# A change to a kernel

A Trainium2 kernel in raw Bass. Each change is traced through the code before it is run; then its result is given, and at the end why.

## The inputs

From the reference program:

~~~python
kernel_name = 'mk_conv_attn_hybrid_d2_conv_nchw512_r4_a742fb'
~~~

The reference program's inputs, by name, type and shape:

~~~text
x: float32 [4, 128, 16, 16]
L0_conv_gn_g: float32 [128]
L0_conv_gn_b: float32 [128]
L0_conv_pin_w: float32 [128, 128]
L0_conv_pin_b: float32 [128]
L0_conv_ln1_g: float32 [128]
L0_conv_ln1_b: float32 [128]
L0_conv_vproj_w: float32 [128, 128]
L0_conv_vproj_b: float32 [128]
L0_conv_mvp_w: float32 [128, 128]
L0_conv_mvp_b: float32 [128]
L0_conv_soff_w: float32 [128, 128]
L0_conv_soff_b: float32 [128]
L0_conv_attw_w: float32 [128, 64]
L0_conv_attw_b: float32 [64]
L0_conv_mop_w: float32 [128, 128]
L0_conv_mop_b: float32 [128]
L0_conv_dout_w: float32 [128, 128]
L0_conv_dout_b: float32 [128]
L0_conv_ln3_g: float32 [128]
L0_conv_ln3_b: float32 [128]
L0_conv_geglu_w: float32 [128, 1024]
L0_conv_geglu_b: float32 [1024]
L0_conv_dense_w: float32 [512, 128]
L0_conv_dense_b: float32 [128]
L0_conv_pout_w: float32 [128, 128]
L0_conv_pout_b: float32 [128]
L1_attn_wq: float32 [128, 128]
L1_attn_wk: float32 [128, 128]
L1_attn_wv: float32 [128, 128]
L1_attn_wproj: float32 [128, 128]
L1_ffn_gate_weight: float32 [16, 128]
L1_ffn_w1: float32 [16, 512, 128]
L1_ffn_w2: float32 [16, 128, 512]
~~~

## The kernel

This version passes the check below. Parts that the changes do not touch are left out, as marked.

~~~python
from contextlib import ExitStack
import concourse.bass as bass
from concourse import mybir
ALU = mybir.AluOpType
ACT = mybir.ActivationFunctionType
AX_X = mybir.AxisListType.X
F32 = mybir.dt.float32
BF16 = mybir.dt.bfloat16
F32R = mybir.dt.float32r
U32 = mybir.dt.uint32
I32 = mybir.dt.int32
P = 128
B, C, HW = 4, 128, 256
T = B * HW
TILES = T // P
HALF = T // 2
NH, DH, NP = 8, 16, 8
HP = NH * NP
GROUPS = 8
NK = 3
PARTS = 3
AH, AD = 8, 16
HROWS = 64
SPLIT = 3 * AD
PAIRS = AH // 2
E, TOPK, F = 16, 2, 512
FT = F // P
GE = 4
EPS = 1e-5
ROUND = 1.5 * 2 ** 23
def columns(**widths):
    at, where = 0, {}
    for name, n in widths.items():
        where[name] = (at, at + n)
        at += n
    return where, at
WAT, WTOTAL = columns(pin=C, vprojT=C, mvp=C, mopT=C, dout=C, soff=2 * HP, attw=HP,
                      geglu=2 * GE * P, denseT=GE * P, pout=C, wq=AH * HROWS, wk=AH * HROWS, wv=C, wproj=C, gate=E)
VAT, VTOTAL = columns(gn_g=1, gn_b=1, ln1_g=1, ln1_b=1, vproj_b=1, mop_b=1,
                      ln3_g=1, ln3_b=1, geglu_b=2 * GE, dense_b=1)
RAT, RTOTAL = columns(mvp_b=C, soff_b=2 * HP, attw_b=HP, pin_b=C, dout_b=C, pout_b=C)
def build(nc, x, weights, vectors, rows, w1_t, w2_t, out):
    with ExitStack() as ctx:
        def sb(name, shape, dt=F32):
            return ctx.enter_context(nc.sbuf_tensor(name, shape, dt))
        def sem(name):
            return ctx.enter_context(nc.semaphore(name))
        ps = ctx.enter_context(nc.psum_tensor("ps", [P, 8, 512], F32))
# ... lines 49 to 62 left out
        zero_c = sb("zero_c", [P, E])
        shift_c = sb("shift_c", [P, NK])
        row_groups = sb("row_groups", [P, 2, 4])
        row_group = sb("row_group", [P, 4])
# ... lines 67 to 78 left out
        def W(name):
            a, b = WAT[name]
            return w_sb[:, a:b]
        def V(name, j=0):
            a, _ = VAT[name]
            return v_sb[:, a + j:a + j + 1]
        def R(name):
            a, b = RAT[name]
            return r_sb[:, a:b]
        def tok(name):
            return sb(name, [P, TILES, C])
# ... lines 90 to 94 left out
        msda_c = xn
        t1_k = tok("t1_k")
        t1_c = sb("t1_c", [P, T])
        hn = q_c
# ... lines 99 to 102 left out
        o_c = xn
        x2_k = t1_k
        z2 = q_c
        x2_c = t1_c
# ... lines 107 to 126 left out
        b_dp = sb("b_dp", [P, P])
        proj = sb("proj", [P, TILES, 3 * HP])
        hat_x = sb("hat_x", [P, TILES, HP])
        lmax = sb("lmax", [P, TILES * NH])
        lsum = sb("lsum", [P, TILES * NH])
        aw = sb("aw", [P, TILES * NH, NP])
        y_pos = sb("y_pos", [P, TILES, HP])
        y_half = sb("y_half", [P, TILES, HP])
        pair = sb("pair", [P, TILES, HP])
        pair_sq = sb("pair_sq", [P, TILES, HP])
        terms = sb("terms", [P, TILES, NH, 4, NP], BF16)
        y_rest = sb("y_rest", [P, TILES, HP])
        hat_y = sb("hat_y", [P, NK, TILES, HP])
        wk3 = sb("wk3", [P, TILES, HP, NK])
        terms_t = sb("terms_t", [P, 2, T], BF16)
        n_val = B * NH * NK * DH
        hot_words = 2 * NP * HALF // 2
        hot = arena[:, 0:hot_words].bitcast(BF16).rearrange("r (u p b q) -> r u p b q", u=2, p=NP, b=B)
        val_p = [arena[:, hot_words + i * n_val // 2:hot_words + (i + 1) * n_val // 2].bitcast(BF16).rearrange(
            "r (b h k d) -> r b h k d", b=B, h=NH, k=NK) for i in range(PARTS)]
        at_r = hot_words + PARTS * n_val // 2
        val_r = arena[:, at_r:at_r + n_val].rearrange("r (b h k d) -> r b h k d", b=B, h=NH, k=NK)
        prod = hat_y[:, :, :, :].rearrange("q k t r -> q (k t r)").rearrange(
            "q (s b n d) -> q s b n d", s=2, b=2, d=DH)
        msda = sb("msda", [P, TILES, NH, DH])
# ... lines 152 to 159 left out
        prob_t = wk3[:, :, :, :].rearrange("q t n k -> q (t n k)")[:, 0:2 * 2 * HW].rearrange(
            "k (s c) -> k s c", s=2)
        o_raw = proj[:, :, :].rearrange("q t n -> q (t n)")[:, 0:2 * HW]
        inv_sum = sb("inv_sum", [P, 2, AH])
        o_tok = msda
        lg = sb("lg", [P, TILES, E])
        top = sb("top", [P, TILES, 8])
        top_i = sb("top_i", [P, TILES, 8], U32)
        top_f = sb("top_f", [P, TILES, TOPK])
        oh1 = sb("oh1", [P, TILES, E])
        oh2 = sb("oh2", [P, TILES, E])
        chosen = sb("chosen", [P, TILES, E])
        chosen_b = pair_sq[:, :, :].rearrange("t a b -> t (a b)").bitcast(BF16).rearrange(
            "t (a e) -> t a e", a=TILES)
        chosen_t = pair[:, :, :].rearrange("e a b -> e (a b)").bitcast(BF16)
        gap = sb("gap", [P, TILES])
        e2 = sb("e2", [P, TILES])
        e2p = sb("e2p", [P, TILES])
        rw1 = sb("rw1", [P, TILES])
        rw2 = sb("rw2", [P, TILES])
        route = sb("route", [P, TILES, E])
        route_t = terms[0:E, :, :, :, :].rearrange("e t h c p -> e (t h c p)").bitcast(F32)
        cnt = sb("cnt", [P, E])
        inv_cnt = sb("inv_cnt", [P, E])
        z2_h = nrm[:, :, :].rearrange("c t k -> c (t k)")
        z2_l = t0_k[:, :, :].rearrange("c t k -> c (t k)")
        silu_junk = y_half[:, :, :].bitcast(BF16).rearrange("f a b -> f (a b)")
        h_sum = sb("h_sum", [P, E, FT])
        h_mean = sb("h_mean", [P, 2, FT])
        h_col = sb("h_col", [P, 2, FT, E])
        y_mean = sb("y_mean", [E, P])
        def sems(names):
            return [sem(n) for n in names.split()]
        ld_x = [sem(f"ld_x{b}") for b in range(B)]
        ld_v, ld_r, ld_wa, ld_wb, ld_wc, ld_w2 = sems("ld_v ld_r ld_wa ld_wb ld_wc ld_w2")
        ld_w1 = sems("ld_w1_even ld_w1_odd")
        stored, pool_step, dve_step, consts, sel_ready, dve_consts = sems(
            "stored pool_step dve_step consts sel_ready dve_consts")
        bias_ready, = sems("bias_ready")
        gn_moments, gn_grouped, gn_varied, gn_stded, xn_ready = sems(
            "gn_moments gn_grouped gn_varied gn_stded xn_ready")
        pin_mm, t0_ready, fuse_mm, fuse_ready = sems("pin_mm t0_ready fuse_mm fuse_ready")
        lns = {n: {k: sem(f"{n}_{k}") for k in ("var", "std", "rstd", "norm", "turned", "out")}
               for n in ("ln1", "ln3", "lna", "lnf")}
        proj_mm, proj_ready, val_mm, val_ready, val_p0, val_r1, val_p1 = sems(
            "proj_mm proj_ready val_mm val_ready val_p0 val_r1 val_p1")
        y_halved, pair_ready, sq_ready, logit_sub, logit_exp, x_sided, hat_x_ready, rest_ready, y_sided, hat_y_ready = sems(
            "y_halved pair_ready sq_ready logit_sub logit_exp x_sided hat_x_ready rest_ready y_sided hat_y_ready")
        terms_ready, terms_mm, terms_t_ready, wk3_ready = sems("terms_ready terms_mm terms_t_ready wk3_ready")
        dist_mm, hot_ready, g_ready, g_free, prod_free = sems("dist_mm hot_ready g_ready g_free prod_free")
        msda_mm, msda_c_ready, out_mm, t1_ready, t1_mm, t1_c_ready = sems(
            "msda_mm msda_c_ready out_mm t1_ready t1_mm t1_c_ready")
        gate_mm, lin_mm, gelu_ready, ff_ready, x1_mm, x1_ready = sems(
            "gate_mm lin_mm gelu_ready ff_ready x1_mm x1_ready")
        qk_mm, high_ready, qk_ready, v_mm, v_ready, v_zeroed, v_placed = sems(
            "qk_mm high_ready qk_ready v_mm v_ready v_zeroed v_placed")
        sc_mm, nmax_ready, nt_mm, nmax_t_ready, st_mm, prob_ready, pv_mm = sems(
            "sc_mm nmax_ready nt_mm nmax_t_ready st_mm prob_ready pv_mm")
        o_raw_ready, turn_mm = sems("o_raw_ready turn_mm")
        inv_ready, o_ready, ot_mm, o_c_ready, ap_mm, x2_ready, x2_mm, x2_c_ready = sems(
            "inv_ready o_ready ot_mm o_c_ready ap_mm x2_ready x2_mm x2_c_ready")
        lg_mm, gap_ready, e2_ready, route_ready, rt_mm, route_t_ready, cnt_mm = sems(
            "lg_mm gap_ready e2_ready route_ready rt_mm route_t_ready cnt_mm")
        z2_parted, w1h_ready, w1_parted, mb_mm, xm_ready, h_mm, h_used = sems(
            "z2_parted w1h_ready w1_parted mb_mm xm_ready h_mm h_used")
        hmean_ready, hcol_ready, y_mm, y_ready, moe_mm, y_out_ready = sems(
            "hmean_ready hcol_ready y_mm y_ready moe_mm y_out_ready")
        def half(t, h):
            return t[:, h * HALF:(h + 1) * HALF]
        def four(t, h):
            return t[:, 4 * h:4 * h + 4, :].rearrange("k t c -> k (t c)")
        def rows4(t):
            return t.unsqueeze(1).to_broadcast([P, 4, P])
        def proj_ps(h):
            return ps[:, 4 * h:4 * h + 2, :].rearrange("k a (t n) -> k (a t) n", t=2)[:, :, 0:3 * HP]
        def val_ps(b):
            return ps[:, (6, 7, 2, 3)[b], 0:NK * C]
        def psum4(bank):
            return ps[:, bank, :].rearrange("k (t c) -> k t c", t=4)
        HOT_CREDIT, G_CREDIT, FREE_CREDIT, H_CREDIT, Y_CREDIT, O_CREDIT = 2, 3, 2, 2 * FT, 2, 1
        block = ctx.enter_context(nc.Block())
        @block.sync
        def _(sp):
            a, b1 = WAT["mvp"][1], WAT["attw"][1]
            for b in range(B):
                sp.dma_start(x_sb[:, b * HW:(b + 1) * HW], x[b]).then_inc(ld_x[b], 16)
            sp.dma_start(v_sb[:, :], vectors).then_inc(ld_v, 16)
            sp.dma_start(w_sb[:, 0:a], weights[:, 0:a]).then_inc(ld_wa, 16)
            sp.dma_start(r_sb[:, :], rows.to_broadcast([P, RTOTAL])).then_inc(ld_r, 16)
            sp.dma_start(w_sb[:, a:b1], weights[:, a:b1]).then_inc(ld_wb, 16)
            sp.dma_start(w_sb[:, b1:], weights[:, b1:]).then_inc(ld_wc, 16)
            for n in range(2):
                sp.dma_start(w1_sb[:, n, :], w1_t[n]).then_inc(ld_w1[n], 16)
            sp.wait_ge(g_ready, 4 * NH + G_CREDIT)
            sp.dma_start(w2_sb, w2_t).then_inc(ld_w2, 16)
            with sp.Fori(0, E // 2 - 1) as i:
                for n in range(2):
                    sp.wait_ge(w1_parted, 2 * i + n + 1)
                    sp.dma_start(w1_sb[:, n, :], w1_t[bass.ds(2 * i + 2 + n, 1)].rearrange("e d f -> (e d) f")).then_inc(
                        ld_w1[n], 16)
            for h in range(2):
                sp.wait_ge(y_out_ready, h + 1)
                sp.dma_start(out[2 * h:2 * h + 2].rearrange("b c l -> c b l"),
                             half(y_out, h).rearrange("c (b l) -> c b l", b=2)).then_inc(stored, 16)
            sp.wait_ge(stored, 32)
        @block.gpsimd
        def _(pool):
            nc.gpsimd.memset(one_c[:, :], 1.0)
            nc.gpsimd.memset(ident[:, :], 0.0).then_inc(pool_step, 1)
            nc.gpsimd.memset(group_mean[:, :], GROUPS / C).then_inc(pool_step, 1)
            pool.wait_ge(pool_step, 2)
            gm = group_mean[:, :].rearrange("c (g i) -> c g i", g=GROUPS)
            per = C // GROUPS
            nc.gpsimd.affine_select(out=gm, in_=gm, compare_op=ALU.is_ge, fill=0.0, base=0,
                                    pattern=[[-per, GROUPS], [0, per]], channel_multiplier=1).then_inc(pool_step, 1)
            pool.wait_ge(pool_step, 3)
            nc.gpsimd.affine_select(out=gm, in_=gm, compare_op=ALU.is_ge, fill=0.0, base=per - 1,
                                    pattern=[[per, GROUPS], [0, per]], channel_multiplier=-1).then_inc(consts, 1)
            nc.gpsimd.affine_select(out=ident[:, :], in_=ident[:, :], compare_op=ALU.not_equal, fill=1.0,
                                    base=0, pattern=[[-1, P]], channel_multiplier=1).then_inc(consts, 1)
            nc.gpsimd.iota(row_i[:, :], pattern=[[0, 1]], base=0, channel_multiplier=1).then_inc(consts, 1)
            nc.gpsimd.iota(expert_i[:, :], pattern=[[1, E]], base=0, channel_multiplier=0).then_inc(consts, 1)
            nc.gpsimd.iota(own_i[:, :, :], pattern=[[1, E], [-1, E]], base=0, channel_multiplier=0).then_inc(consts, 1)
            nc.gpsimd.memset(terms[:, :, :, :, :], 0.0).then_inc(consts, 1)
            nc.gpsimd.affine_select(out=ident_less[:, :], in_=one_c[:, 0:1].to_broadcast([P, P]), compare_op=ALU.is_equal,
                                    fill=0.0, base=0, pattern=[[-1, P]], channel_multiplier=1).then_inc(pool_step, 1)
            pool.wait_ge(pool_step, 4)
            nc.gpsimd.memset(ident_less[:, P - 1:P], 0.0).then_inc(consts, 1)
            s3 = sel[:, :, :, :].rearrange("k h p j -> k (h p) j")
            nc.gpsimd.iota(s3, pattern=[[0, 4 * NP], [-2, P]], base=0, channel_multiplier=0,
                           allow_small_or_imprecise_dtypes=True).then_inc(sel_ready, 1)
            for k, (op, fill) in enumerate([(ALU.is_equal, 0.0), (ALU.not_equal, 1.0), (ALU.not_equal, 1.0)]):
                pool.wait_ge(sel_ready, k + 1)
                nc.gpsimd.affine_select(out=sel[:, :, :, :], in_=sel[:, :, :, :], compare_op=op, fill=fill, base=-NP * k,
                                        pattern=[[-32, 4], [-1, NP], [0, P]], channel_multiplier=1).then_inc(sel_ready, 1)
            def hat(out, at, k, spare, sided, ready, n):
                nc.gpsimd.tensor_scalar(out, at, 1.0 - k, 1.0, ALU.add, ALU.min)
                nc.gpsimd.tensor_scalar(spare, at, float(-k), 0.0, ALU.add, ALU.max).then_inc(sided, 1)
                pool.wait_ge(sided, n + 1)
                nc.gpsimd.tensor_tensor(out, out, spare, ALU.subtract).then_inc(ready, 1)
            pool.wait_ge(proj_ready, 4)
            hat(hat_x[:, :, :], proj[:, :, 0:HP], 0, hat_y[:, 0, :, :], x_sided, hat_x_ready, 0)
            pool.wait_ge(hat_x_ready, 1)
            pool.wait_ge(rest_ready, 1)
            for k in range(NK):
                hat(hat_y[:, k, :, :], y_rest[:, :, :], k, hat_y[:, k + 1, :, :] if k + 1 < NK else y_half[:, :, :],
                    y_sided, hat_y_ready, k)
                pool.wait_ge(hat_y_ready, k + 1)
            pool.wait_ge(x1_mm, TILES)
            for slot in range(2):
                nc.gpsimd.memset(v_wide[:, slot, :, :, :], 0.0).then_inc(v_zeroed, 1)
                pool.wait_ge(v_zeroed, slot + 1)
                for i in range(4):
                    nc.gpsimd.memset(v_wide[:, slot, :, i::4, 32 * i + AD:32 * i + AD + 1], 1.0)
            def place_values(b, slot):
                for i in range(4):
                    ins = nc.gpsimd.tensor_tensor(
                        v_wide[:, slot, :, i::4, 32 * i:32 * i + AD],
                        v_k[:, bass.ds(2 * b, 2), :].rearrange("k t (h d) -> k t h d", h=AH)[:, :, i::4, :],
                        one_c[:, 0:1].unsqueeze(2).unsqueeze(3).to_broadcast([P, 2, 2, AD]), ALU.mult)
                ins.then_inc(v_placed, 1)
            pool.wait_ge(v_ready, 2)
            place_values(0, 0)
            place_values(1, 1)
            with pool.Fori(1, B // 2) as i:
                for n in range(2):
                    pool.wait_ge(pv_mm, 2 * AH * i + AH * n - AH + FREE_CREDIT)
                    place_values(2 * i + n, n)
            nc.gpsimd.memset(chosen_b[:, :, :], 0.0).then_inc(pool_step, 1)
            for h in range(2):
                pool.wait_ge(lns["lnf"]["out"], h + 1)
                nc.gpsimd.tensor_copy(half(z2_h, h).bitcast(F32R), half(z2, h)).then_inc(z2_parted, 1)
            for h in range(2):
                pool.wait_ge(z2_parted, h + 1)
                nc.gpsimd.tensor_tensor(half(z2_l, h), half(z2, h), half(z2_h, h), ALU.subtract).then_inc(z2_parted, 1)
            with pool.Fori(0, E // 2) as i:
                for n in range(2):
                    pool.wait_ge(ld_w1[n], 16 * i + 16)
                    pool.wait_ge(h_mm, 2 * FT * i + FT * n + FT)
                    nc.gpsimd.tensor_tensor(w1_h[:, n, :], w1_sb[:, n, :],
                                            one_c[:, 0:1].to_broadcast([P, F]), ALU.mult).then_inc(w1h_ready, 1)
                    pool.wait_ge(w1h_ready, 2 * i + n + 1)
                    nc.gpsimd.tensor_tensor(w1_l[:, n, :], w1_sb[:, n, :], w1_h[:, n, :].bitcast(F32),
                                            ALU.subtract).then_inc(w1_parted, 1)
        CONSTS = 7
        VALUE_ORDER = (2, 3, 0, 1)
        @block.scalar
        def _(act):
            def ln_std_of(s, halves=(0, 1)):
                for h in halves:
                    act.wait_ge(s["var"], h + 1)
                    nc.scalar.activation(ln_std[:, 4 * h:4 * h + 4], ln_mv[:, 4 * h:4 * h + 4, 1], ACT.Sqrt,
                                         bias=eps_c[:, 0:1]).then_inc(s["std"], 1)
            def ln_out(s, bank, dst, gain=1.0, bias=0.0):
                for h in range(2):
                    act.wait_ge(s["turned"], 4 * (h + 1))
                    nc.scalar.activation(half(dst, h), ps[:, bank + h, :], ACT.Identity,
                                         scale=gain, bias=bias).then_inc(s["out"], 1)
            act.wait_ge(dve_consts, 1)
            act.wait_ge(gn_varied, 1)
            nc.scalar.activation(gn_std[:, :], gn_var[:, :], ACT.Sqrt, bias=eps_c[:, 0:1]).then_inc(gn_stded, 1)
            for h in range(2):
                ln_std_of(lns["ln1"], (h,))
                nc.scalar.activation(four(t0_k, h), ps[:, h, :], ACT.Copy).then_inc(t0_ready, 1)
            act.wait_ge(fuse_mm, 1)
            nc.scalar.activation(fused[:, :, :].rearrange("c n k -> c (n k)"), ps[:, 4, :], ACT.Copy).then_inc(fuse_ready, 1)
            act.wait_ge(fuse_mm, 2)
            nc.scalar.activation(w_dp[:, :, :].rearrange("c n k -> c (n k)"), ps[:, 5, :], ACT.Copy).then_inc(fuse_ready, 1)
            nc.scalar.activation(b_dp[:, :], ps[:, 6, 0:P], ACT.Copy).then_inc(fuse_ready, 1)
            act.wait_ge(ld_v, 16)
            ln_out(lns["ln1"], 2, q_c, V("ln1_g"), V("ln1_b"))
            for h in range(2):
                act.wait_ge(y_halved, h + 1)
                for j in range(2):
                    t = 4 * h + 2 * j
                    nc.scalar.activation(proj[:, t:t + 2, :], proj_ps(h)[:, 2 * j:2 * j + 2, :], ACT.Copy).then_inc(
                        proj_ready, 1)
            act.wait_ge(pair_ready, 1)
            nc.scalar.activation(pair_sq[:, :, :], pair[:, :, :], ACT.Square).then_inc(sq_ready, 1)
            def value_rows(s, b):
                return s[:, b, :, :, :].rearrange("r h k d -> r k h d")
            def first_part(n, b):
                act.wait_ge(val_mm, n + 1)
                nc.scalar.activation(value_rows(val_p[0], b), val_ps(b).rearrange("r (k h d) -> r k h d", k=NK, h=NH),
                                     ACT.Copy).then_inc(val_p0, 1)
            for n, b in enumerate(VALUE_ORDER[:3]):
                first_part(n, b)
            for g in range(2):
                act.wait_ge(terms_mm, TILES * (g + 1))
                nc.scalar.activation(terms_t[:, g, :], ps[:, g, :].bitcast(BF16), ACT.Copy).then_inc(terms_t_ready, 1)
            first_part(3, VALUE_ORDER[3])
            def one_hots(i, u, which=range(NP // 2)):
                act.wait_ge(g_ready, 4 * i + 2 * u + 1)
                for c in which:
                    act.wait_ge(dist_mm, 8 * i + 4 * u + c + 1)
                    nc.scalar.activation(hot[:, u, 2 * c:2 * c + 2, :, :],
                                         ps[:, 2 * (c % 2):2 * (c % 2) + 2, :].rearrange("r p (b q) -> r p b q", b=B),
                                         ACT.Relu, scale=-1.0, bias=one_less_sq[:, 0:1]).then_inc(hot_ready, 1)
            one_hots(0, 0, range(0, 2))
            act.wait_ge(val_r1, B)
            nc.scalar.activation(val_p[1], val_r, ACT.Copy).then_inc(val_p1, 1)
            one_hots(0, 0, range(2, 4))
            act.wait_ge(logit_sub, 1)
            nc.scalar.activation(aw[:, :, :], aw[:, :, :], ACT.Exp).then_inc(logit_exp, 1)
            with act.Fori(0, NH - 1) as i:
                one_hots(i, 1)
                one_hots(i + 1, 0)
            one_hots(NH - 1, 1)
            for h in range(2):
                act.wait_ge(msda_mm, 4 * (h + 1))
                nc.scalar.activation(half(msda_c, h), ps[:, h, :], ACT.Copy).then_inc(msda_c_ready, 1)
            ln_std_of(lns["ln3"])
            ln_out(lns["ln3"], 4, hn, V("ln3_g"), V("ln3_b"))
            n = 0
            for j in range(GE):
                for h in range(2):
                    act.wait_ge(gate_mm, n + 1)
                    if n >= 2:
                        act.wait_ge(ff_ready, n - 1)
                    nc.scalar.activation(gelu_g[:, n % 2, :], ps[:, n % 2, :], ACT.Gelu,
                                         bias=V("geglu_b", GE + j)).then_inc(gelu_ready, 1)
                    n += 1
            for h in range(2):
                act.wait_ge(t1_mm, 4 * (h + 1))
                nc.scalar.activation(half(t1_c, h), ps[:, 6 + h, :], ACT.Copy).then_inc(t1_c_ready, 1)
            ln_std_of(lns["lna"])
            ln_out(lns["lna"], 6, z1)
            def high_parts(b, slot, n):
                act.wait_ge(qk_mm, 4 * b + n + 1)
                q_or_k, pairs = n // 2, slice(2 * (n % 2), 2 * (n % 2) + 2)
                nc.scalar.activation(qkp[q_or_k][:, slot, pairs, :],
                                     ps[:, 6 + n % 2, :].rearrange("c (n t) -> c n t", n=2), ACT.Identity,
                                     scale=high_by[:, q_or_k:q_or_k + 1]).then_inc(high_ready, 1)
            def exp_scores(b, h):
                act.wait_ge(st_mm, AH * b + h + 1)
                act.wait_ge(pv_mm, AH * b + h + 1)
                nc.scalar.activation(prob_t[:, h % 2, :], ps[:, 2 + h % 2, :], ACT.Exp).then_inc(prob_ready, 1)
            def attend(b, slot, last):
                for h in range(AH):
                    exp_scores(b, h)
                    if h in (0, 1) and not last:
                        for n in (2 * h, 2 * h + 1):
                            high_parts(b + 1, 1 - slot, n)
                act.wait_ge(pv_mm, AH * b + AH + FREE_CREDIT)
                nc.scalar.activation(o_raw, ps[:, 4, :], ACT.Copy).then_inc(o_raw_ready, 1)
            act.wait_ge(dve_consts, 2)
            for n in range(4):
                high_parts(0, 0, n)
            for h in range(2):
                act.wait_ge(v_mm, 4 * (h + 1))
# ... lines 450 to 475 left out
        def _(dve):
            count = [0]
            def link(ins):
                count[0] += 1
                ins.then_inc(dve_step, 1)
                dve.wait_ge(dve_step, count[0])
            def ln_stats(s, src, h):
                for t in range(4 * h, 4 * h + 4):
                    ins = nc.vector.bn_stats(ln_st[:, t, :], src[:, t, :])
                link(ins)
                for t in range(4 * h, 4 * h + 4):
                    ins = nc.vector.bn_aggr(ln_mv[:, t, :], ln_st[:, t, :])
                ins.then_inc(s["var"], 1)
            def ln_apply(s, src):
                for h in range(2):
                    dve.wait_ge(s["std"], h + 1)
                    nc.vector.reciprocal(ln_rstd[:, 4 * h:4 * h + 4], ln_std[:, 4 * h:4 * h + 4]).then_inc(s["rstd"], 1)
                    dve.wait_ge(s["rstd"], h + 1)
                    dve.wait_ge(s["var"], h + 1)
                    for t in range(4 * h, 4 * h + 4):
                        nc.vector.tensor_scalar(nrm[:, t, :], src[:, t, :], ln_mv[:, t, 0:1], ln_rstd[:, t:t + 1],
                                                ALU.subtract, ALU.mult).then_inc(s["norm"], 1)
            nc.vector.memset(ones_mean[:, :], 1.0 / P)
            nc.vector.memset(zero_c[:, :], 0.0)
            for k in range(NK):
                nc.vector.memset(shift_c[:, k:k + 1], float(-k))
            nc.vector.memset(eps_c[:, :], EPS).then_inc(dve_consts, 1)
            for b in range(B):
# ... lines 504 to 509 left out
            link(nc.vector.tensor_tensor(gn_sq[:, :], gn_mv[:, :, 0], gn_mv[:, :, 0], ALU.mult))
            nc.vector.tensor_tensor(gn_mv[:, :, 1], gn_mv[:, :, 1], gn_sq[:, :], ALU.add).then_inc(gn_moments, 1)
            dve.wait_ge(gn_grouped, 1)
            link(nc.vector.tensor_copy(gn_g[:, :, :], ps[:, 7, 0:2 * B].rearrange("c (b m) -> c b m", b=B)))
# ... lines 514 to 523 left out
            link(nc.vector.tensor_tensor(gn_sq[:, :], gn_g[:, :, 0], gn_scale[:, :], ALU.mult))
            link(nc.vector.tensor_scalar(gn_shift[:, :], gn_sq[:, :], -1.0, V("gn_b"), ALU.mult, ALU.add))
            for b in range(B):
                cols = slice(b * HW, (b + 1) * HW)
                nc.vector.tensor_scalar(xn[:, cols], x_sb[:, cols], gn_scale[:, b:b + 1], gn_shift[:, b:b + 1],
                                        ALU.mult, ALU.add).then_inc(xn_ready, 1)
            dve.wait_ge(consts, CONSTS)
            nc.vector.tensor_copy(ident_b[:, :], ident[:, :])
# ... lines 532 to 534 left out
            link(nc.vector.tensor_tensor(one_less_sq[:, :], row_f[:, :], row_f[:, :], ALU.mult))
            nc.vector.tensor_scalar(one_less_sq[:, :], one_less_sq[:, :], -1.0, 1.0, ALU.mult, ALU.add)
            link(nc.vector.tensor_reduce(row_groups[:, :, :], ident[:, :].rearrange("p (u g i) -> p u g i", u=2, g=4),
                                         AX_X, ALU.add))
            link(nc.vector.tensor_tensor(row_group[:, :], row_groups[:, 0, :], row_groups[:, 1, :], ALU.add))
            for n, scale in enumerate((AD ** -0.5, 1.0)):
                low = row_group[:, n + 1:n + 2]
                nc.vector.tensor_scalar(raw_by[:, n:n + 1], low, scale, None, ALU.mult)
                nc.vector.tensor_scalar(high_by[:, n:n + 1], low, -2.0 * scale, scale, ALU.mult, ALU.add)
            nc.vector.tensor_copy(pick[:, :], ident[0:AH, 0:AH]).then_inc(dve_consts, 1)
            nc.vector.memset(gap[:, 0:1], 0.0).then_inc(hot_ready, HOT_CREDIT)
            nc.vector.memset(gap[:, 1:2], 0.0).then_inc(g_ready, G_CREDIT)
            nc.vector.memset(gap[:, 2:3], 0.0).then_inc(g_free, FREE_CREDIT)
            nc.vector.memset(gap[:, 3:4], 0.0).then_inc(prod_free, FREE_CREDIT)
            for h in range(2):
                dve.wait_ge(pin_mm, 4 * (h + 1))
                ln_stats(lns["ln1"], ps[:, 0:2, :].rearrange("k a (t c) -> k (a t) c", c=C), h)
            dve.wait_ge(t0_ready, 2)
            ln_apply(lns["ln1"], t0_k)
            for h in range(2):
                tiles = slice(4 * h, 4 * h + 4)
                dve.wait_ge(proj_mm, 4 * (h + 1))
                nc.vector.tensor_scalar(y_half[:, tiles, :], proj_ps(h)[:, :, HP:2 * HP], 0.5, (HW - 3) / 4,
                                        ALU.mult, ALU.add).then_inc(y_halved, 1)
            dve.wait_ge(y_halved, 2)
            link(nc.vector.tensor_scalar(y_half[:, :, :], y_half[:, :, :], 0.0, float(HW // 2 - 1), ALU.max, ALU.min))
            nc.vector.tensor_scalar(pair[:, :, :], y_half[:, :, :], ROUND, -ROUND, ALU.add, ALU.add).then_inc(pair_ready, 1)
            def by_head(t):
                return t[:, :, :].rearrange("q t (h p) -> q t h p", p=NP)
            dve.wait_ge(pair_ready, 1)
            link(nc.vector.tensor_tensor(terms[:, :, :, 1, :], by_head(pair), by_head(pair), ALU.mult))
            nc.vector.tensor_copy(terms[:, :, :, 0, :], by_head(pair))
            dve.wait_ge(sq_ready, 1)
            nc.vector.tensor_tensor(terms[:, :, :, 2, :], by_head(pair_sq), terms[:, :, :, 1, :],
                                    ALU.subtract).then_inc(terms_ready, 1)
            dve.wait_ge(proj_ready, 4)
            link(nc.vector.tensor_scalar(y_pos[:, :, :], proj[:, :, HP:2 * HP], 1.0, (HW - 1) / 2, ALU.mult, ALU.add))
            nc.vector.scalar_tensor_tensor(out=y_rest[:, :, :], in0=pair[:, :, :], scalar=-2.0, in1=y_pos[:, :, :],
                                           op0=ALU.mult, op1=ALU.add).then_inc(rest_ready, 1)
            for n, b in enumerate(VALUE_ORDER):
                dve.wait_ge(val_p0, n + 1)
                nc.vector.tensor_tensor(val_r[:, b, :, :, :].rearrange("r h k d -> r k h d"),
                                        val_ps(b).rearrange("r (k h d) -> r k h d", k=NK, h=NH),
                                        val_p[0][:, b, :, :, :].rearrange("r h k d -> r k h d"),
                                        ALU.subtract).then_inc(val_r1, 1)
            logits = proj[:, :, 2 * HP:].rearrange("q t (h p) -> q t h p", p=NP)
            l3 = lmax[:, :].rearrange("q (t h) -> q t h", h=NH)
            a4 = aw[:, :, :].rearrange("q (t h) p -> q t h p", h=NH)
            link(nc.vector.tensor_reduce(l3, logits, AX_X, ALU.max))
            nc.vector.tensor_tensor(a4, logits, l3.unsqueeze(3).to_broadcast([P, TILES, NH, NP]),
                                    ALU.subtract).then_inc(logit_sub, 1)
            dve.wait_ge(val_p1, 1)
            nc.vector.tensor_tensor(val_p[2], val_r, val_p[1], ALU.subtract).then_inc(val_p1, 1)
            dve.wait_ge(logit_exp, 1)
            link(nc.vector.tensor_reduce(lsum[:, :], aw[:, :, :], AX_X, ALU.add))
            link(nc.vector.reciprocal(lsum[:, :], lsum[:, :]))
            link(nc.vector.tensor_tensor(aw[:, :, :], aw[:, :, :],
                                         lsum[:, :].unsqueeze(2).to_broadcast([P, TILES * NH, NP]), ALU.mult))
            dve.wait_ge(hat_x_ready, 1)
            flat = aw[:, :, :].rearrange("q (t h) p -> q t (h p)", h=NH)
            link(nc.vector.scalar_tensor_tensor(out=hat_x[:, :, :], in0=hat_x[:, :, :], scalar=0.0, in1=flat,
                                                op0=ALU.max, op1=ALU.mult))
            for k in range(NK):
                dve.wait_ge(hat_y_ready, k + 1)
                nc.vector.scalar_tensor_tensor(out=wk3[:, :, :, k], in0=hat_y[:, k, :, :], scalar=0.0, in1=hat_x[:, :, :],
                                               op0=ALU.max, op1=ALU.mult).then_inc(wk3_ready, 1)
            dve.wait_ge(wk3_ready, NK)
            with dve.Fori(0, NH) as i:
                for u in range(2):
                    for c in range(2):
                        dve.wait_ge(g_ready, 4 * i + 2 * u + c + 1 + G_CREDIT)
                        dve.wait_ge(prod_free, 4 * i + 2 * u + c + 1)
                        g = ps[:, 4 + 2 * c:6 + 2 * c, 0:NP * NK * DH].rearrange("q b (n d) -> q b n d", d=DH)
                        w = wk3[:, 4 * c + u:4 * c + u + 3:2, bass.ds(i * NP, NP), :].rearrange("q b p k -> q b (p k)")
                        nc.vector.tensor_tensor(prod[:, c, :, :, :], g,
                                                w.unsqueeze(3).to_broadcast([P, 2, NP * NK, DH]),
                                                ALU.mult).then_inc(g_free, 1)
                    for c in range(2):
                        dve.wait_ge(g_free, 4 * i + 2 * u + c + 1 + FREE_CREDIT)
                        nc.vector.tensor_reduce(msda[:, 4 * c + u:4 * c + u + 3:2, bass.ds(i, 1), :].rearrange(
                                                    "q b h d -> q b (h d)"),
                                                prod[:, c, :, :, :].rearrange("q b n d -> q b d n"),
                                                AX_X, ALU.add).then_inc(prod_free, 1)
            for h in range(2):
                nc.vector.tensor_tensor(t0_k[:, 4 * h:4 * h + 4, :], t0_k[:, 4 * h:4 * h + 4, :], rows4(b_out),
                                        ALU.add).then_inc(t0_ready, 1)
            for h in range(2):
                dve.wait_ge(out_mm, 4 * (h + 1))
                dve.wait_ge(t0_ready, 3 + h)
                nc.vector.tensor_tensor(t1_k[:, 4 * h:4 * h + 4, :], psum4(2 + h), t0_k[:, 4 * h:4 * h + 4, :],
                                        ALU.add).then_inc(t1_ready, 1)
                dve.wait_ge(t1_ready, h + 1)
                ln_stats(lns["ln3"], t1_k, h)
            ln_apply(lns["ln3"], t1_k)
            n = 0
            for j in range(GE):
                for h in range(2):
                    dve.wait_ge(gelu_ready, n + 1)
                    dve.wait_ge(lin_mm, n + 1)
                    nc.vector.scalar_tensor_tensor(out=half(ff[:, j, :], h), in0=ps[:, 2 + n % 2, :],
                                                   scalar=V("geglu_b", j), in1=gelu_g[:, n % 2, :],
                                                   op0=ALU.add, op1=ALU.mult).then_inc(ff_ready, 1)
                    n += 1
            for h in range(2):
                dve.wait_ge(x1_mm, 4 * (h + 1))
                nc.vector.tensor_tensor(x1_k[:, 4 * h:4 * h + 4, :], psum4(4 + h), rows4(b_dp[:, :]), ALU.add).then_inc(x1_ready, 1)
                dve.wait_ge(x1_ready, h + 1)
                ln_stats(lns["lna"], x1_k, h)
            ln_apply(lns["lna"], x1_k)
# ... lines 644 to 647 left out
            def parts(b, slot, n):
                dve.wait_ge(high_ready, 4 * b + n + 1)
                q_or_k, pairs = n // 2, slice(2 * (n % 2), 2 * (n % 2) + 2)
                to = qkp[q_or_k][:, slot, pairs, :]
                nc.vector.scalar_tensor_tensor(out=to, in0=ps[:, 6 + n % 2, :].rearrange("c (n t) -> c n t", n=2),
                                               scalar=raw_by[:, q_or_k:q_or_k + 1], in1=to.bitcast(F32),
                                               op0=ALU.mult, op1=ALU.add).then_inc(qk_ready, 1)
            def row_max(b, h):
                dve.wait_ge(sc_mm, AH * b + h + 1)
                nc.vector.tensor_reduce(nmax[:, :, h], ps[:, h % 2, :].rearrange("q (t k) -> q t k", t=2),
                                        AX_X, ALU.max, negate=True).then_inc(nmax_ready, 1)
            def max_rows(b, slot):
                dve.wait_ge(nt_mm, b + 1)
                nc.vector.tensor_copy(nmax_t[:, slot, :], ps[0:AH, 0, 0:HW]).then_inc(nmax_t_ready, 1)
# ... lines 662 to 686 left out
            for h in range(2):
                dve.wait_ge(ap_mm, 4 * (h + 1))
                nc.vector.tensor_tensor(x2_k[:, 4 * h:4 * h + 4, :], psum4(h), x1_k[:, 4 * h:4 * h + 4, :],
                                        ALU.add).then_inc(x2_ready, 1)
                dve.wait_ge(x2_ready, h + 1)
                ln_stats(lns["lnf"], x2_k, h)
# ... lines 693 to 705 left out
            link(nc.vector.tensor_tensor(oh2[:, :, :], ex, top_f[:, :, 1:2].to_broadcast([P, TILES, E]), ALU.is_equal))
            link(nc.vector.tensor_tensor(chosen[:, :, :], oh1[:, :, :], oh2[:, :, :], ALU.add))
            dve.wait_ge(pool_step, 5)
            nc.vector.tensor_copy(chosen_b[:, :, 0:E], chosen[:, :, :]).then_inc(route_ready, 1)
# ... lines 710 to 714 left out
            def masked(e, n):
                dve.wait_ge(h_mm, FT * e + FT)
                for h in range(2):
                    dve.wait_ge(mb_mm, 2 * e + h + 1)
                    nc.vector.tensor_tensor(half(xm_h[:, n, :], h), half(z2_h, h), ps[:, h, :], ALU.mult)
                    nc.vector.tensor_tensor(half(xm_l[:, n, :], h), half(z2_l, h), ps[:, h, :],
                                            ALU.mult).then_inc(xm_ready, 1)
            def means(e, n):
                dve.wait_ge(h_used, FT * e + FT + FREE_CREDIT)
                dve.wait_ge(y_mm, e + 1)
                nc.vector.tensor_scalar(h_mean[:, n, :], h_sum[:, bass.ds(e, 1), :].rearrange("p e f -> p (e f)"),
                                        inv_cnt[:, bass.ds(e, 1)], None, ALU.mult).then_inc(hmean_ready, 1)
                dve.wait_ge(hmean_ready, e + 1)
                nc.vector.tensor_tensor(h_col[:, n, :, :], h_mean[:, n, :].unsqueeze(2).to_broadcast([P, FT, E]),
                                        own_f[:, bass.ds(e, 1), :].to_broadcast([P, FT, E]),
                                        ALU.mult).then_inc(hcol_ready, 1)
            def expert_pair(i, first, last):
                masked(2 * i + 1, 1)
                if not first:
                    means(2 * i - 1, 1)
                if not last:
                    masked(2 * i + 2, 0)
                means(2 * i, 0)
            dve.wait_ge(z2_parted, 4)
            masked(0, 0)
            dve.wait_ge(e2_ready, 1)
            link(nc.vector.tensor_scalar(e2p[:, :], e2[:, :], 1.0, None, ALU.add))
            link(nc.vector.reciprocal(rw1[:, :], e2p[:, :]))
            link(nc.vector.tensor_tensor(rw2[:, :], e2[:, :], rw1[:, :], ALU.mult))
            nc.vector.tensor_tensor(oh1[:, :, :], oh1[:, :, :], rw1[:, :].unsqueeze(2).to_broadcast([P, TILES, E]), ALU.mult)
            link(nc.vector.tensor_tensor(oh2[:, :, :], oh2[:, :, :],
                                         rw2[:, :].unsqueeze(2).to_broadcast([P, TILES, E]), ALU.mult))
            nc.vector.tensor_tensor(route[:, :, :], oh1[:, :, :], oh2[:, :, :], ALU.add).then_inc(route_ready, 1)
            dve.wait_ge(cnt_mm, 1)
            link(nc.vector.tensor_scalar(cnt[:, :], ps[:, 7, 0:E], float(P), 1.0, ALU.mult, ALU.max))
# ... lines 750 to 759 left out
            for h in range(2):
                dve.wait_ge(moe_mm, h + 1)
                dve.wait_ge(x2_c_ready, h + 1)
                nc.vector.tensor_tensor(half(y_out, h), half(x2_c, h), ps[:, 2 + h, :], ALU.add).then_inc(y_out_ready, 1)
        @block.tensor
        def _(pe):
            def turn(s, bank):
                for t in range(TILES):
                    pe.wait_ge(s["norm"], t + 1)
                    nc.tensor.transpose(ps[:, bank + t // 4, P * (t % 4):P * (t % 4) + P], nrm[:, t, :],
                                        ident[:, :]).then_inc(s["turned"], 1)
            def tile_of(bank, t):
                return ps[:, bank + t // 4, P * (t % 4):P * (t % 4) + P]
# ... lines 773 to 799 left out
            soff_attw = w_sb[:, WAT["soff"][0]:WAT["attw"][1]]
            r_proj = r_sb[:, RAT["soff_b"][0]:RAT["attw_b"][1]].unsqueeze(1).to_broadcast([P, 2, 3 * HP])
            def proj_bias(h):
                for j in range(2):
                    nc.tensor.matmul(proj_ps(h)[:, 2 * j:2 * j + 2, :], ident[:, :], r_proj, start=True, stop=False,
                                     skip_group_check=True)
# ... lines 806 to 815 left out
            def values(b):
                o = val_ps(b).rearrange("r (k c) -> r k c", k=NK)
                nc.tensor.matmul(o[:, 0:2, :], ident[:, :], b_val.unsqueeze(1).to_broadcast([P, 2, P]),
                                 start=True, stop=False, skip_group_check=True)
                nc.tensor.matmul(o[:, 2, :], ident_less[:, :], b_val, start=False, stop=False, skip_group_check=True)
                for k in range(NK):
                    rows_k = P if k < 2 else P - 1
                    first = b * HW + k
                    ins = nc.tensor.matmul(o[0:rows_k, k, :], q_c[:, first:first + 2 * rows_k - 1:2], w_val,
                                           start=False, stop=True, skip_group_check=True)
                ins.then_inc(val_mm, 1)
# ... lines 827 to 842 left out
            def distances(i, u, c):
                pe.wait_ge(hot_ready, 8 * i + 4 * u + c + 1)
                for p in (2 * c, 2 * c + 1):
                    ins = nc.tensor.matmul(ps[:, 2 * (c % 2) + p % 2, :],
                                           sel[:, bass.ds(i % 4, 1), p, :].rearrange("k h j -> k (h j)"),
                                           terms_t[:, bass.ds(i // 4, 1), u * HALF:(u + 1) * HALF].rearrange(
                                               "k g q -> k (g q)"))
                ins.then_inc(dist_mm, 1)
            def gather(i, u, b):
                if b == 0:
                    pe.wait_ge(hot_ready, 8 * i + 4 * u + 4 + HOT_CREDIT)
                if b % 2 == 0:
                    pe.wait_ge(g_free, 4 * i + 2 * u + b // 2 + 1)
                for p in range(NP):
                    for s in range(PARTS):
                        rhs = val_p[s][:, b, bass.ds(i, 1), :, :].rearrange("r h k d -> r (h k d)")
                        ins = nc.tensor.matmul(ps[:, 4 + b, p * NK * DH:(p + 1) * NK * DH], hot[:, u, p, b, :], rhs,
                                               start=(s == 0), stop=(s == PARTS - 1))
                if b % 2:
                    ins.then_inc(g_ready, 1)
            def sample(i, last):
                for c in range(NP // 2):
                    distances(i, 1, c)
                    gather(i, 0, c)
                for c in range(NP // 2):
                    if not last:
                        distances(i + 1, 0, c)
                    gather(i, 1, c)
# ... lines 871 to 890 left out
            for t in range(TILES):
                pe.wait_ge(t1_ready, t // 4 + 1)
                nc.tensor.transpose(tile_of(6, t), t1_k[:, t, :], ident[:, :]).then_inc(t1_mm, 1)
            turn(lns["ln3"], 4)
            n = 0
# ... lines 896 to 916 left out
            def project(b, n):
                if not (isinstance(b, int) and b == 0 and n < 2):
                    pe.wait_ge(qk_ready, 4 * b + n - 1)
                w = W(("wq", "wk")[n // 2])
                for j in range(2):
                    at_w = (2 * (n % 2) + j) * P
                    ins = nc.tensor.matmul(ps[:, 6 + n % 2, j * HW:(j + 1) * HW], w[:, at_w:at_w + P],
                                           z1[:, bass.ds(b * HW, HW)])
                ins.then_inc(qk_mm, 1)
            def head(slot, q_or_k, h):
                r = HROWS * (h % 2)
                return qkp[q_or_k][r:r + SPLIT, slot, h // 2, :]
            def scores(b, slot, h):
                if h == 0:
                    pe.wait_ge(qk_ready, 4 * b + 4)
                if h == 0 and not (isinstance(b, int) and b == 0):
                    pe.wait_ge(nmax_t_ready, b)
                if h >= 2:
                    pe.wait_ge(nmax_ready, AH * b + h - 1)
                for t in range(2):
                    ins = nc.tensor.matmul(ps[:, h % 2, t * HW:(t + 1) * HW], head(slot, 0, h)[:, t * P:(t + 1) * P],
                                           head(slot, 1, h))
                ins.then_inc(sc_mm, 1)
            def turn_max(b):
                pe.wait_ge(nmax_ready, AH * b + AH)
                for t in range(2):
                    ins = nc.tensor.transpose(ps[0:AH, 0, t * P:(t + 1) * P], nmax[:, t, :], ident[:, :])
                ins.then_inc(nt_mm, 1)
            def scores_t(b, slot, h):
                if h == 0:
                    pe.wait_ge(nmax_t_ready, b + 1)
                pe.wait_ge(prob_ready, AH * b + h + 1)
                for t in range(2):
                    o = ps[:, 2 + h % 2, t * HW:(t + 1) * HW]
                    nc.tensor.matmul(o, pick[:, h:h + 1].to_broadcast([AH, P]), nmax_t[:, slot, :], start=True, stop=False)
                    ins = nc.tensor.matmul(o, head(slot, 1, h)[:, t * P:(t + 1) * P], head(slot, 0, h), start=False, stop=True)
                ins.then_inc(st_mm, 1)
            def weigh_values(b, slot, h):
                pe.wait_ge(prob_ready, AH * b + h + 1 + FREE_CREDIT)
                if h == 0:
                    pe.wait_ge(v_placed, b + 1)
                    pe.wait_ge(o_raw_ready, b + O_CREDIT)
                for t in range(2):
                    ins = nc.tensor.matmul(ps[:, 4, (h // 4) * HW:(h // 4 + 1) * HW], v_wide[:, slot, t, h, :],
                                           prob_t[:, h % 2, t * HW:(t + 1) * HW],
                                           start=(h % 4 == 0 and t == 0), stop=(h % 4 == 3 and t == 1))
                ins.then_inc(pv_mm, 1)
            def turn_out(b):
                pe.wait_ge(o_raw_ready, b + 1 + O_CREDIT)
                pe.wait_ge(o_ready, b + O_CREDIT)
                for t in range(2):
                    for g in range(2):
                        at_t = (2 * t + g) * P
                        ins = nc.tensor.transpose(ps[:, 5, at_t:at_t + P],
                                                  o_raw[:, g * HW + t * P:g * HW + (t + 1) * P], ident[:, :])
                ins.then_inc(turn_mm, 1)
# ... lines 973 to 1031 left out
            def choose(e):
                for h in range(2):
                    if not (isinstance(e, int) and e == 0):
                        pe.wait_ge(xm_ready, 2 * e + h - 1)
                    nc.tensor.matmul(ps[:, h, :], ident_b[:, bass.ds(e, 1)].to_broadcast([P, P]),
                                     half(chosen_t, h)).then_inc(mb_mm, 1)
# ... lines 1038 to 1050 left out
            def mean_out(e, n):
                pe.wait_ge(hcol_ready, e + 1)
                for f in range(FT):
                    ins = nc.tensor.matmul(ps[0:E, 6, 0:P], h_col[:, n, f, :],
                                           w2_sb[:, bass.ds(FT * e + f, 1), :].rearrange("f n d -> f (n d)"),
                                           start=False, stop=False, skip_group_check=True)
                ins.then_inc(y_mm, 1)
            def expert_pair(i, first, last):
                choose(2 * i + 1)
                hidden(2 * i, 0)
                if not first:
                    mean_out(2 * i - 2, 0)
                if not last:
                    choose(2 * i + 2)
                hidden(2 * i + 1, 1)
                if not first:
                    mean_out(2 * i - 1, 1)
# ... lines 1068 to 1086 left out
def kernel(**inputs):
# ... lines 1088 to 1091 left out
    def L(n):
        return a["L0_conv_" + n]
    def thrice(w):
        heads = w.T.reshape(C, AH, AD)
        return np.concatenate([heads] * 3 + [np.zeros_like(heads)], axis=2).reshape(C, AH * HROWS)
    soff_w = L("soff_w").reshape(C, HP, 2).transpose(0, 2, 1).reshape(C, 2 * HP)
    soff_b = L("soff_b").reshape(HP, 2).transpose(1, 0).reshape(2 * HP)
    parts = dict(pin=L("pin_w"), vprojT=L("vproj_w").T, mvp=L("mvp_w"), soff=soff_w, attw=L("attw_w"),
                 mopT=L("mop_w").T, dout=L("dout_w"), geglu=L("geglu_w"),
# ... lines 1101 to 1115 left out
    for name, v in arrays.items():
        v = np.ascontiguousarray(v)
        feeds[f"in_{name}"] = v
        args.append(nc.dram_tensor(f"in_{name}", v.shape, F32, kind="ExternalInput").ap())
    out = nc.dram_tensor("out", (B, C, HW), F32, kind="ExternalOutput").ap()
# ... lines 1121 to 1124 left out
~~~

## The check

Each version is built for the chip and then run in the instruction-level simulator with its race detector on. The run must end, and the outputs must be finite and agree with the reference within bounds. A version can fail by a data race, a semaphore race, a deadlock, NaN or inf, wrong values, a read of memory that it has not written, or a refusal by the build. The simulator fills memory that was never written with NaN and refuses most reads of bytes that still belong to an earlier tile.

## Change 1, to the kernel above

~~~diff
--- before.py
+++ after.py
@@ -203,8 +203,8 @@
                for n in ("ln1", "ln3", "lna", "lnf")}
         proj_mm, proj_ready, val_mm, val_ready, val_p0, val_r1, val_p1 = sems(
             "proj_mm proj_ready val_mm val_ready val_p0 val_r1 val_p1")
-        y_halved, pair_ready, sq_ready, logit_sub, logit_exp, x_sided, hat_x_ready, rest_ready, y_sided, hat_y_ready = sems(
-            "y_halved pair_ready sq_ready logit_sub logit_exp x_sided hat_x_ready rest_ready y_sided hat_y_ready")
+        y_halved, pair_ready, sq_ready, logit_sub, logit_exp, x_sided, hat_x_ready, rest_ready, y_sided, y_abs, hat_y_ready, hat_y2_ready = sems(
+            "y_halved pair_ready sq_ready logit_sub logit_exp x_sided hat_x_ready rest_ready y_sided y_abs hat_y_ready hat_y2_ready")
         terms_ready, terms_mm, terms_t_ready, wk3_ready = sems("terms_ready terms_mm terms_t_ready wk3_ready")
         dist_mm, hot_ready, g_ready, g_free, prod_free = sems("dist_mm hot_ready g_ready g_free prod_free")
         msda_mm, msda_c_ready, out_mm, t1_ready, t1_mm, t1_c_ready = sems(
@@ -292,19 +292,17 @@
                 pool.wait_ge(sel_ready, k + 1)
                 nc.gpsimd.affine_select(out=sel[:, :, :, :], in_=sel[:, :, :, :], compare_op=op, fill=fill, base=-NP * k,
                                         pattern=[[-32, 4], [-1, NP], [0, P]], channel_multiplier=1).then_inc(sel_ready, 1)
-            def hat(out, at, k, spare, sided, ready, n):
+            def hat(out, at, k, spare, sided, ready):
                 nc.gpsimd.tensor_scalar(out, at, 1.0 - k, 1.0, ALU.add, ALU.min)
                 nc.gpsimd.tensor_scalar(spare, at, float(-k), 0.0, ALU.add, ALU.max).then_inc(sided, 1)
-                pool.wait_ge(sided, n + 1)
+                pool.wait_ge(sided, 1)
                 nc.gpsimd.tensor_tensor(out, out, spare, ALU.subtract).then_inc(ready, 1)
+            spare = t1_k[:, :, 0:HP]
             pool.wait_ge(proj_ready, 4)
-            hat(hat_x[:, :, :], proj[:, :, 0:HP], 0, hat_y[:, 0, :, :], x_sided, hat_x_ready, 0)
+            hat(hat_x[:, :, :], proj[:, :, 0:HP], 0, spare, x_sided, hat_x_ready)
             pool.wait_ge(hat_x_ready, 1)
             pool.wait_ge(rest_ready, 1)
-            for k in range(NK):
-                hat(hat_y[:, k, :, :], y_rest[:, :, :], k, hat_y[:, k + 1, :, :] if k + 1 < NK else y_half[:, :, :],
-                    y_sided, hat_y_ready, k)
-                pool.wait_ge(hat_y_ready, k + 1)
+            hat(hat_y[:, 2, :, :], y_rest[:, :, :], 2, spare, y_sided, hat_y2_ready)
             pool.wait_ge(x1_mm, TILES)
             for slot in range(2):
                 nc.gpsimd.memset(v_wide[:, slot, :, :, :], 0.0).then_inc(v_zeroed, 1)
@@ -395,12 +393,16 @@
                     nc.scalar.activation(hot[:, u, 2 * c:2 * c + 2, :, :],
                                          ps[:, 2 * (c % 2):2 * (c % 2) + 2, :].rearrange("r p (b q) -> r p b q", b=B),
                                          ACT.Relu, scale=-1.0, bias=one_less_sq[:, 0:1]).then_inc(hot_ready, 1)
-            one_hots(0, 0, range(0, 2))
             act.wait_ge(val_r1, B)
             nc.scalar.activation(val_p[1], val_r, ACT.Copy).then_inc(val_p1, 1)
-            one_hots(0, 0, range(2, 4))
+            act.wait_ge(rest_ready, 1)
+            for k in range(2):
+                nc.scalar.activation(hat_y[:, k, :, :], y_rest[:, :, :], ACT.Abs,
+                                     bias=shift_c[:, k:k + 1]).then_inc(y_abs, 1)
+            one_hots(0, 0, range(0, 1))
             act.wait_ge(logit_sub, 1)
             nc.scalar.activation(aw[:, :, :], aw[:, :, :], ACT.Exp).then_inc(logit_exp, 1)
+            one_hots(0, 0, range(1, 4))
             with act.Fori(0, NH - 1) as i:
                 one_hots(i, 1)
                 one_hots(i + 1, 0)
@@ -585,6 +587,10 @@
                                     ALU.subtract).then_inc(logit_sub, 1)
             dve.wait_ge(val_p1, 1)
             nc.vector.tensor_tensor(val_p[2], val_r, val_p[1], ALU.subtract).then_inc(val_p1, 1)
+            for k in range(2):
+                dve.wait_ge(y_abs, k + 1)
+                nc.vector.tensor_scalar(hat_y[:, k, :, :], hat_y[:, k, :, :], -1.0, 1.0, ALU.mult, ALU.add).then_inc(
+                    hat_y_ready, 1)
             dve.wait_ge(logit_exp, 1)
             link(nc.vector.tensor_reduce(lsum[:, :], aw[:, :, :], AX_X, ALU.add))
             link(nc.vector.reciprocal(lsum[:, :], lsum[:, :]))
@@ -595,7 +601,10 @@
             link(nc.vector.scalar_tensor_tensor(out=hat_x[:, :, :], in0=hat_x[:, :, :], scalar=0.0, in1=flat,
                                                 op0=ALU.max, op1=ALU.mult))
             for k in range(NK):
-                dve.wait_ge(hat_y_ready, k + 1)
+                if k < 2:
+                    dve.wait_ge(hat_y_ready, k + 1)
+                else:
+                    dve.wait_ge(hat_y2_ready, 1)
                 nc.vector.scalar_tensor_tensor(out=wk3[:, :, :, k], in0=hat_y[:, k, :, :], scalar=0.0, in1=hat_x[:, :, :],
                                                op0=ALU.max, op1=ALU.mult).then_inc(wk3_ready, 1)
             dve.wait_ge(wk3_ready, NK)
~~~

### Trace

**Step 1. Hunks in order.**
- Hunk 1: two new semaphores, `y_abs` and `hat_y2_ready`.
- Hunk 2 (pool): `hat` loses its count and waits `sided` at 1. The scratch becomes `t1_k[:, :, 0:HP]`. Only `hat_y[:, 2]` stays on this engine, signalled by `hat_y2_ready`.
- Hunk 3 (act): `val_p[1]` moves ahead of all one-hots. Two `ACT.Abs` activations write `hat_y[:, 0]` and `hat_y[:, 1]` from `y_rest` with bias `shift_c`. `one_hots(0, 0)` splits into chunk 0 before the Exp and chunks 1 to 3 after it.
- Hunk 4 (dve): two in-place `tensor_scalar` on `hat_y[:, 0]` and `[:, 1]` increment `hat_y_ready`.
- Hunk 5 (dve): the wk3 loop waits `hat_y_ready` at 1 and 2, then `hat_y2_ready` at 1.

**Step 2. Arithmetic.** Does the new form give the same hat? With d = y − k, the old form is min(d+1, 1) − max(d, 0): 1 − d for positive d and 1 + d for negative d, so 1 − |d|. The new one computes Abs(y_rest + bias), then `-1.0, 1.0, ALU.mult, ALU.add`. `shift_c` column k is set by `nc.vector.memset(shift_c[:, k:k + 1], float(-k))`, giving −0 and −1 for k = 0 and 1. Column 2 is unused in printed code. For k = 2, `hat` uses −1 and −2 as before. The values match up to rounding.

**Step 3. Legality.** The Trainium skill's page on ScalarE lists abs among the cheap functions in every table set, and gives ACTIVATE as func(scale·in + bias) with a `[128,1]` pointer bias allowed. `shift_c[:, k:k + 1]` is [128, 1] fp32. `hat_y[:, k, :, :]` and `y_rest[:, :, :]` are both [128, 8, 64]. The pool scratch slice is [128, 8, 64] with a row step of 128 elements, all in SBUF, and has the shape of `hat_x` and of `y_rest`. Every operand fits its engine.

**Step 4. Is `shift_c` written before ACT reads it?** The three memsets carry no increment, but they precede `nc.vector.memset(eps_c[:, :], EPS).then_inc(dve_consts, 1)` on the vector queue, and ACT begins with `act.wait_ge(dve_consts, 1)`. The Trainium skill's PSUM page calls the VectorE queue strict FIFO, with engine-attached updates firing on completion. That alone speaks of queue order, so a stronger line is useful: before the Abs, ACT also waits `rest_ready` at 1, raised far later on DVE, after many `link` calls that wait for a later DVE instruction's completion. The memsets are long finished.

**Step 5. Scratch in `t1_k`.** Could it collide?
- First use: `spare` is written, `x_sided` reaches 1, the pool waits for 1, and the subtract reads it and raises `hat_x_ready`.
- Second use: the pool waits `hat_x_ready` at 1 before writing `spare` again, so the reuse is ordered even across the eight cores. `y_sided` is a separate semaphore, also used once, so both waits at 1 are exact.
- Next writer: DVE writes `t1_k` with `psum4(2 + h)`, after `dve.wait_ge(hat_y2_ready, 1)`, which is raised by the subtract that reads `spare` last.
- Earlier contents: `t1_k = tok("t1_k")` is its own tensor, and its printed alias `x2_k` is used later. Further aliases could stand in lines 99 to 102 or 107 to 126, which are left out.

All 64 columns of each tile are written before being read, so no NaN enters.

**Step 6. `hat_y` ownership.** Slices 0 and 1: ACT writes, `y_abs` 1 and 2; DVE waits `k + 1`, rewrites in place, and raises `hat_y_ready` 1 and 2; the wk3 instructions wait for those. `hat_y_ready` now has DVE as its only printed source, so no other increment can meet those waits. Slice 2: the pool's first `tensor_scalar` writes it, the subtract updates it after `y_sided`, and DVE waits `hat_y2_ready`. Does the first pool `tensor_scalar` finish before the subtract rereads it? `sided` sits on the second one; each core handles its own 16 partitions in order, and all operands keep their partitions. The same pair then covers `out`.

Formerly `hat_y[:, 0]` was the pool's scratch for `hat_x`; that write is gone, so ACT's Abs cannot meet it. `prod` overlays `hat_y`, but it is first written after `dve.wait_ge(wk3_ready, NK)`, when all three slices have been read.

**Step 7. `y_rest`.** DVE writes it and raises `rest_ready` to 1. The pool and ACT each wait for 1 and only read it. No printed line writes it again.

**Step 8. Deadlock, ACT against DVE.**
ACT: four `first_part` calls → `val_r1` 4 → `val_p1` → `rest_ready` → two Abs → one-hot 0 → `logit_sub` → Exp → one-hots 1 to 3.
DVE: `sq_ready` → `proj_ready` 4 → `rest_ready` → `val_p0` 1 to 4 → `val_r1` 4 → `logit_sub` → `val_p1` 1 → `val_p[2]` → `y_abs` 1, 2 → `logit_exp` → `hat_x_ready` → wk3.
Each DVE wait that ACT meets needs, of DVE, only earlier DVE items: `y_abs` comes before the Exp in ACT's order, and `logit_sub` before `y_abs` in DVE's. The pool needs only `proj_ready` and `rest_ready`. No cycle arises there.

**Step 9. Deadlock and PSUM banks with PE.** One-hot 0 waits `g_ready` 1, met by the credit of 3, and `dist_mm` 1. Can `distances(0, 0, 0)` need something now later on ACT? It waits `hot_ready` 1, and DVE's credit is 2. The lines that first call it (871 to 890) are left out. The passing order already required distances 0 and 1 before `val_p1`, and distances 2 and 3 before the Exp; so whatever waits stand there, chunk 0 needs neither.

Counts: chunks 0 and 1 pass at `hot_ready` 1 and 2. Chunk 2 needs 3, supplied by one-hot 0. Chunk 3 needs 4, from one-hot 1 after the Exp; ACT reaches one-hot 1 because `dist_mm` 2 needs, of `hot_ready`, only the credit. `distances(0, 1, 0)` needs 5, that is three one-hots, and one-hot 2 is the last reader of banks 0 and 1. `gather(0, 0, 0)` needs 6, all four. Middle trip i = 3: `one_hots(3, 1)` then `one_hots(4, 0)`, unchanged. The last, `one_hots(7, 1)`, follows the loop. Total increments stay 64.

Banks 2 and 3 hold value rows for batches 2 and 3 until DVE's `val_r1`. Chunk 1's matmuls write there under credit alone, so their guard is in left-out PE lines. ACT's reads of those banks, `first_part` for batches 2 and 3, keep their place, and no PE instruction moved. Delayed one-hots only delay PE.

**Step 10. `val_p[1]` moved.** It still follows `act.wait_ge(val_r1, B)`. `hot` occupies arena words 0 to `hot_words`, and `val_p` and `val_r` begin beyond it, so exchanging their order creates no overlap.

**Step 11. Removed waits.** The pool's `hat_y_ready` waits guarded reuse of the next `hat_y` slice as scratch; that reuse is gone. After the new hat the pool waits `x1_mm` before `v_wide`. The old `y_half` scratch use is gone too, which leaves later `silu_junk` writes with fewer neighbours.

**Step 12. Weighing.** No fault follows from printed lines. The riskiest new access is the pool's scratch in `t1_k`, closed by `pool.wait_ge(hat_x_ready, 1)` between its uses and by `dve.wait_ge(hat_y2_ready, 1)` before DVE's write. What remains is an unseen alias of `t1_k`. The forecast is that the version passes.

Verdict before the run: it passes the check (chance of passing: 88 in 100).

### Result

The version passed the check.

## Why change 1 passed

A near version failed with a data race:

~~~text
RaceCondition: Single-core race (core 0)
WRITE(y_half) without proper synchronization with prior op READ(y_half) which is DVE instruction #77, but this WRITE is only synchronized with DVE instructions through #75.
Prior Instruction I-781 : DVE TensorScalarPtr wait:S[dve_step]>=16 out=[dt.float32@pair_set:[[512, 128], [1, 512]]] in=[dt.float32@y_half_set:[[512, 128], [1, 512]], 12582912, -12582912] op0=AluOpType.add reverse0=False op1=AluOpType.add reverse1=False apply_transpose=False is_tensor_scalar_addr=False is_scalar_tensor_tensor=False is_tensor_tensor_scan=False negate_second_output=False  update:S[pair_ready]++1
[cut]
~~~

From that version to this one:

~~~diff
--- before.py
+++ after.py
@@ -298,9 +298,10 @@
                 pool.wait_ge(sided, 1)
                 nc.gpsimd.tensor_tensor(out, out, spare, ALU.subtract).then_inc(ready, 1)
+            spare = t1_k[:, :, 0:HP]
             pool.wait_ge(proj_ready, 4)
-            hat(hat_x[:, :, :], proj[:, :, 0:HP], 0, y_half[:, :, :], x_sided, hat_x_ready)
+            hat(hat_x[:, :, :], proj[:, :, 0:HP], 0, spare, x_sided, hat_x_ready)
             pool.wait_ge(hat_x_ready, 1)
             pool.wait_ge(rest_ready, 1)
-            hat(hat_y[:, 2, :, :], y_rest[:, :, :], 2, y_half[:, :, :], y_sided, hat_y2_ready)
+            hat(hat_y[:, 2, :, :], y_rest[:, :, :], 2, spare, y_sided, hat_y2_ready)
             pool.wait_ge(x1_mm, TILES)
             for slot in range(2):
~~~

The change breaks most easily at the Pool scratch. The first `hat` starts after `pool.wait_ge(proj_ready, 4)` alone. ACT raises `proj_ready` after `act.wait_ge(y_halved, h + 1)`, so the wait orders Pool only behind the two DVE writes that raise `y_halved`. DVE then clamps `y_half` and reads it into `pair`.

The near version passed `y_half[:, :, :]` as scratch. The message names a write of `y_half`, which the repair shows to be Pool's, against DVE #77, the `TensorScalarPtr` with ±12582912 that increments `pair_ready`, while that write is synchronized only through #75. The rule, from the message, is that a write must be ordered after every earlier read of the same bytes.

In the passing kernel the first `hat` used `hat_y[:, 0, :, :]` as scratch, and `y_half` served only for k = 2, after `pool.wait_ge(rest_ready, 1)`. DVE raises `rest_ready` after the `pair` read.

Here `spare = t1_k[:, :, 0:HP]` has no earlier printed user. Its two uses are separated by `pool.wait_ge(hat_x_ready, 1)`. DVE's later write of `t1_k` follows `dve.wait_ge(hat_y2_ready, 1)`, raised by the subtract that reads the scratch last. The ACT and DVE handover of slices 0 and 1 runs through `y_abs` and `hat_y_ready`.

The trace in hindsight. The forecast was right. Step 5 decided it: it follows both scratch uses and finds the waits on `hat_x_ready` and `hat_y2_ready`. Step 11 notes that the `y_half` scratch use is gone, but does not say that `proj_ready` would not have ordered it behind the `pair` read.

The counts in step 9 hold: `gather(0, 0, 0)` needs 6, a credit of 2 plus four one-hots, and the one-hot increments total 64.

Steps 5 and 9 rested partly on left-out lines: further aliases of `t1_k`, and the PE guard of banks 2 and 3. The pass settles both for the simulator only; a chip was not run.

To carry over. When a change gives an engine a different scratch buffer, check that the wait in front of its first write covers the last earlier reader of those bytes, not only the producer of the data being computed.
